# A change to a kernel

A Trainium2 kernel in raw Bass. Each change is traced through the code before it is run; then its result is given, and at the end why.

## The inputs

From the reference program:

~~~python
kernel_name = 'mk_vit_tower_cls_d1_tok_img512_r4_8c1fb7'
~~~

The reference program's inputs, by name, type and shape:

~~~text
x: float32 [32, 1, 128, 128]
cls_tok: float32 [1, 1, 128]
L0_tok_W1_w: float32 [128, 256]
L0_tok_W1_b: float32 [128]
L0_tok_W1_sw: float32 [128, 256]
L0_tok_W1_sb: float32 [128]
L0_tok_W2_w: float32 [128, 256]
L0_tok_W2_b: float32 [128]
L0_tok_W2_sw: float32 [128, 256]
L0_tok_W2_sb: float32 [128]
L0_tok_W3_w: float32 [128, 128]
L0_tok_W3_b: float32 [128]
L0_tok_eps_in1: float32 [256]
L0_tok_eps_out1: float32 [128]
L0_tok_eps_in2: float32 [256]
L0_tok_eps_out2: float32 [128]
L0_attn_Wq: float32 [128, 128]
L0_attn_bq: float32 [128]
L0_attn_Wk: float32 [128, 128]
L0_attn_bk: float32 [128]
L0_attn_Wv: float32 [128, 128]
L0_attn_bv: float32 [128]
L0_attn_Wo: float32 [128, 128]
L0_attn_bo: float32 [128]
L0_attn_rel_k: float32 [137, 16]
L0_attn_rel_v: float32 [137, 16]
L0_ffn_Wr: float32 [8, 128]
L0_ffn_br: float32 [8]
L0_ffn_W1: float32 [8, 128, 256]
L0_ffn_b1: float32 [8, 256]
L0_ffn_W2: float32 [8, 256, 128]
L0_ffn_b2: float32 [8, 128]
~~~

## The kernel

This version passes the check below. Parts that the changes do not touch are left out, as marked.

~~~python
from contextlib import ExitStack
import numpy as np
import concourse.bass as bass
from concourse import mybir
ALU = mybir.AluOpType
ACT = mybir.ActivationFunctionType
AX_X = mybir.AxisListType.X
F32 = mybir.dt.float32
F32R = mybir.dt.float32r
P = 128
IMG = 32
NPATCH = 64
PAIRS = IMG // 2
TOK = IMG * NPATCH
C = 128
PIX = 256
H, HD = 8, 16
PJ = H // 2
HALF = P // 2
QC = NPATCH + 1
# ... lines 21 to 29 left out
NT = PAIRS + 1
FB = ALL // 5
GROUPS = [range(4 * g, min(4 * g + 4, NT)) for g in range(5)]
LAST = [range(16, 17), range(0, 4), range(4, 8), range(8, 12), range(12, 14), range(14, 16)]
AHEAD = 4
K_ID, K_PE, K_E8, K_VM, K_E8T = 0, 128, 256, 384, 512
K_PM, K_HP, K_KP, K_PR, K_PRIO = 640, 644, 646, 648, 664
K_ALL = 672
V_B1, V_SB1, V_EO1, V_B2, V_SB2, V_EO2, V_BQ, V_BK, V_BV, V_FB1 = 0, 1, 2, 3, 4, 5, 6, 7, 8, 9
NVEC = V_FB1 + E * FH // P
M_W3, M_WR, M_RK, M_RV, M_XC = 0, 128, 136, 265, 330
# ... lines 41 to 46 stand in the diff
def constants():
    p = np.arange(P)[:, None]
    c = np.arange(P)[None, :]
    k = np.zeros((P, K_ALL), np.float32)
    k[:, K_ID:K_ID + P] = p == c
    pos = np.arange(NPATCH, dtype=np.float32)[:, None]
    div = np.exp(np.arange(0, C, 2, dtype=np.float32) * np.float32(-np.log(10000.0) / C))
    ang = pos * div
    pe = np.stack([np.sin(ang), np.cos(ang)], axis=-1).reshape(NPATCH, C)
    k[:, K_PE:K_PE + C] = np.concatenate([pe, pe], axis=0)
    k[:, K_E8:K_E8 + P] = p // HD == c % H
    k[:, K_VM:K_VM + P] = p % 2 == (c // HD) % 2
    k[:, K_E8T:K_E8T + P] = p % H == c // HD
    k[:, K_PM:K_PM + 2] = (p // 32) % 2 == np.arange(2)
    k[:, K_HP:K_HP + 2] = (p // HD) % 2 == np.arange(2)
    k[:, K_KP:K_KP + 2] = p // NPATCH == np.arange(2)
    k[:, K_PR:K_PR + PAIRS] = p // H == np.arange(PAIRS)
    k[:, K_PRIO:K_PRIO + E] = E - np.arange(E)[None, :]
    return k
def vit_kernel(nc, consts, x, cls_tok, W1_w, W1_b, W1_sw, W1_sb, W2_w, W2_b, W2_sw, W2_sb, W3_w, W3_b,
               eps_in1, eps_out1, eps_in2, eps_out2, Wq, bq, Wk, bk, Wv, bv, Wo, bo, rel_k, rel_v,
               Wr, br, fW1, fb1, fW2, fb2, out):
    with ExitStack() as ctx:
        def sb(name, cols, parts=P):
            return ctx.enter_context(nc.sbuf_tensor(name, [parts, cols], F32))
# ... lines 72 to 74 left out
        bank = [banks[:, 512 * i:512 * (i + 1)] for i in range(8)]
        kc = sb("kc", K_ALL)
        ident = kc[:, K_ID:K_ID + P]
        region_c = sb("region_c", PJ * IMG * QC)
        PT = region_c[:, :].rearrange("p (j b q) -> p j b q", j=PJ, b=IMG)
# ... lines 80 to 83 left out
        HB = region_d[:, :].rearrange("p (u s t) -> p u s t", u=2, s=2)
        pc_rep = region_d[:, 2 * TOK + 64:2 * TOK + 576].rearrange("p (u h d) -> p u h d", u=4, h=H)
        wprep = region_d[:, 0:1024].rearrange("p (w i) -> p w i", w=4)
        ei = region_d[:, 1024:1536]
        ei_root = region_d[:, 1536:2048]
        ei_sign = region_d[:, 2048:2560]
        wn = region_d[:, 2560:3072].rearrange("p (w i) -> p w i", w=2)
        rvd = region_d[:, 3072:3072 + QC * HD].rearrange("p (q d) -> p q d", q=QC)
        QT = sb("QT", ALL)
        xn2T = QT
        KT = sb("KT", NT * P)
# ... lines 95 to 105 stand in the diff
        OTc = OT[:, TOK:ALL]
        vbd = sb("vbd", IMG * C)
        VBD = vbd[:, :].rearrange("p (b c) -> p b c", b=IMG)
        RVBD = sb("RVBD", QC * 32)
        RV = RVBD[:, :].rearrange("p (q s d) -> p q s d", q=QC, s=2)
        stb = sb("stb", 1024)
        ST = [stb[:, 0:512], stb[:, 512:1024]]
        tmpx = sb("tmpx", 8 * QC)
        misc = sb("misc", M_ALL)
        W3T = misc[:, M_W3:M_W3 + C]
# ... lines 116 to 130 left out
        rel_rows = sb("rel_rows", 3 * C)
# ... lines 132 to 139 left out
        nb = sb("nb", 4)
        stats = sb("stats", NT * 6)
        mv = sb("mv", NT * 2)
        ve = sb("ve", NT)
        rstd = sb("rstd", NT)
        nmr = sb("nmr", NT)
        mhalf = sb("mhalf", 4)
        clsv = sb("clsv", 8)
        kcq = sb("kcq", NPATCH)
        vcq = sb("vcq", NPATCH)
# ... lines 150 to 156 stand in the diff
        ntop = sb("ntop", 4 * H)
# ... lines 158 to 164 stand in the diff
        combT = vbd[:, 0:5 * P]
        combP = vbd[:, 5 * P:10 * P]
        comb = combP.rearrange("p (t e) -> p t e", e=32)
        early = ExitStack()
        region_a = early.enter_context(nc.sbuf_tensor("region_a", [P, 8192], F32))
        xraw = region_a[:, 0:4096].rearrange("p (s n) -> p s n", s=2)
        xperm = region_a[:, 4096:8192]
        A2 = region_a[:, :].rearrange("p (j b q) -> p j b q", j=PJ, b=IMG)
        region_b = early.enter_context(nc.sbuf_tensor("region_b", [P, 4096], F32))
        xT = region_b[:, :].rearrange("p (r t) -> p r t", r=2)
        KM = region_b[:, :].rearrange("p (t s) -> p t s", s=2)
        early.close()
        w1_sb = sb("w1_sb", E * FH)
        w2_all = sb("w2_all", E * 2 * C)
        w2_sb = w2_all[:, :].rearrange("p (e s d) -> p e s d", e=E, s=2)
        w1_hi, w1_lo, x_hi, x_lo = (ctx.enter_context(nc.sbuf_tensor(n, [P, w], F32R)) for n, w in (
            ("w1_hi", E * FH), ("w1_lo", E * FH), ("x_hi", ALL), ("x_lo", ALL)))
        names = """d_const d_rows d_bias d_w1 d_w2 d_x0 d_x1 d_x2 d_small d_rel d_rvd d_attn d_ffn d_fw1 d_out d_out2 w1hi_ok w1_split
        xlo_ok xloD_ok xhi_ok vec_ps vecs_ok eo_act ei_act wn_ok wnT_ps wnT_okA wnT_ok cls_n misc_ps misc_ok nb_ok d_w0
# ... lines 184 to 190 stand in the diff
        S = {n: sem(n) for n in names}
        def chain(eng, name):
            n = [0]
            def link(ins):
                n[0] += 1
                ins.then_inc(S[name], 1)
                eng.wait_ge(S[name], n[0])
            return link
        UNITS = [(e, blk, s) for blk in range(5) for e in range(2) for s in range(2)]
        UNITS += [(e, blk, s) for e in range(2, E) for blk in range(5) for s in range(2)]
# ... lines 201 to 211 left out
            return AHEAD + 2 + c
        def out_done(u):
            return u + 1 if u < AHEAD else u - 1
        def out_bank(u):
            return 4 + u % 4
        def a2_bank(i, g):
            return (2, 4, 0, 2, 0, 2, 0, 2)[i] + g
        def group(p):
            return p // 2 if p < PAIRS - 2 else p - 7
        def closes(p):
# ... lines 222 to 229 stand in the diff
        @block.sync
        def _(sp_):
            xv = x.rearrange("(s b) o (i r) w -> s (b o i) (r w)", s=2, i=8)
            for half in range(2):
                sp_.dma_start(xraw[:, 0, half * 1024:(half + 1) * 1024],
                              xv[0, :, half * 1024:(half + 1) * 1024]).then_inc(S[f"d_x{half}"], 16)
            for r, b in ((V_EO1, eps_out1), (V_EO2, eps_out2), (V_B1, W1_b), (V_SB1, W1_sb), (V_B2, W2_b),
                         (V_SB2, W2_sb)):
                sp_.dma_start(rows[r:r + 1, :], b.unsqueeze(0)).then_inc(S["d_rows"], 16)
            for i, w in enumerate((W2_w, W2_sw)):
# ... lines 240 to 243 left out
            for par in range(2):
                src = bass.AP(tensor=rel_v.tensor, offset=rel_v.offset + 5 * HD, ap=[[HD, NPATCH], [1, QC * HD]])
                sp_.dma_start(region_d[NPATCH * par:NPATCH * par + NPATCH, 3072:3072 + QC * HD], src).then_inc(S["d_rvd"], 16)
# ... lines 247 to 249 left out
            sp_.wait_ge(S["st_ok"], 5)
# ... lines 251 to 253 left out
            sp_.wait_ge(S["st_ok"], 10)
            for f in range(4):
                sp_.dma_start(h0v[32 * f:32 * f + 32, :, :], oq[f]).then_inc(S["d_h0q"], 16)
            sp_.wait_ge(S["st_ok"], PAIRS)
# ... lines 258 to 260 left out
            for g, tiles in enumerate(LAST[1:], 1):
                sp_.wait_ge(S["acc_ok"], out_done(out_expert(E - 1, g)))
                tt = slice(tiles[0], tiles[-1] + 1)
# ... lines 264 to 267 left out
        def _(pool):
# ... lines 269 to 271 left out
            for r, b in ((V_BQ, bq), (V_BK, bk), (V_BV, bv)):
                g.dma_start(rows[r:r + 1, :], b.unsqueeze(0)).then_inc(S["d_bias"], 16)
            g.dma_start(clsr[0:IMG, :], cls_tok.rearrange("a b c -> (a b) c").to_broadcast([IMG, C]))\
                .then_inc(S["d_cls"], 16)
            g.dma_start(w3[:, :], W3_w).then_inc(S["d_w3"], 16)
            g.dma_start(rel_rows[:, 0:C].rearrange("p (h d) -> p h d", h=H),
                        relk8[4:132].to_broadcast([P, H, HD])).then_inc(S["d_rel"], 16)
            g.dma_start(rel_rows[0:1, C:2 * C].rearrange("p (h d) -> p h d", h=H),
                        relk8[132:133].to_broadcast([1, H, HD])).then_inc(S["d_rel"], 16)
            g.dma_start(rel_rows[0:65, 2 * C:3 * C].rearrange("p (h d) -> p h d", h=H),
                        relv8[4:69].to_broadcast([65, H, HD])).then_inc(S["d_rel"], 16)
            g.dma_start(wr[0:E, :], Wr).then_inc(S["d_rel"], 16)
            g.dma_start(posb[:, :], W3_b.unsqueeze(0).to_broadcast([P, C])).then_inc(S["d_small"], 16)
            g.dma_start(bob[:, :], bo.unsqueeze(0).to_broadcast([P, C])).then_inc(S["d_small"], 16)
            g.dma_start(brb[:, :], br.unsqueeze(0).to_broadcast([P, E])).then_inc(S["d_small"], 16)
# ... lines 287 to 291 left out
            g.tensor_tensor(clsn[0:1, 2:3], clsn[0:1, 1:2], mhalf[0:1, 0:1], ALU.pow).then_inc(S["rstd_c"], 1)
            bb = [P, BLK // NPATCH, NPATCH]
# ... lines 294 to 297 left out
            def class_key(n):
                b = slice(n * BLK, (n + 1) * BLK)
# ... lines 300 to 306 left out
                g.tensor_tensor(tc_[:, b].rearrange("p (b q) -> p b q", q=NPATCH),
                                QT[:, b].rearrange("p (b q) -> p b q", q=NPATCH),
                                kcq[:, :].unsqueeze(1).to_broadcast(bb), ALU.mult).then_inc(S["tc_ok"], 1)
# ... lines 310 to 314 left out
            for n in range(NBLK):
                hv = h0[:, n * BLK:(n + 1) * BLK].rearrange("p (t c) -> p t c", c=C)
                ins = g.tensor_tensor(hv, hv, bob[:, :].unsqueeze(1).to_broadcast([P, TPB, C]), ALU.add)
# ... lines 318 to 320 left out
            def difference(p):
                n, slots, cols = members(p)
                pool.wait_ge(S["top_ok"], p + 1)
                if p >= 4:
                    pool.wait_ge(S["pc_ok"], group(p - 4) + 1)
                g.tensor_tensor(SPc[:, slots], ntop[:, cols].rearrange("p (n h) -> p n h", h=H),
                                nSc[:, (p - n + 1) * H:(p + 1) * H].rearrange("p (n h) -> p n h", h=H), ALU.subtract)\
                    .then_inc(S["dc_ok"], 1)
            def class_share(p):
                n, slots, cols = members(p)
                pool.wait_ge(S["r_ok"], group(p) + 1)
# ... lines 332 to 338 stand in the diff
                g.tensor_tensor(ev, ev, rv, ALU.mult).then_inc(S["pn_ok"], 1)
            def repeat(u):
                pool.wait_ge(S["pc_ok"], group(2 * u + 1) + 1)
                if u >= 2:
                    pool.wait_ge(S["pcT_ps"], u - 1)
                g.tensor_copy(pc_rep[:, 2 * (u % 2):2 * (u % 2) + 2, :, :].rearrange("p r h d -> p (r h) d"),
                              PcA[:, 16 * u:16 * u + 16].unsqueeze(2).to_broadcast([P, 16, HD]))\
# ... lines 346 to 372 stand in the diff
                m, w = (P, TPB) if n < NBLK else (IMG, 1)
                t = slice(n * TPB, n * TPB + w)
                pool.wait_ge(S["ve2_ok"], n + 1)
                g.tensor_tensor(rstd[0:m, t], ve[0:m, t], mhalf[0:m, 0:w], ALU.pow).then_inc(S["rstd2_ok"], 1)
                if n < 3:
                    pool.wait_ge(S["rstd2_ok"], n + 1)
                    pool.wait_ge(S["nm_ok"], n + 1)
                    g.tensor_tensor(nmr[0:m, t], nmr[0:m, t], rstd[0:m, t], ALU.mult).then_inc(S["nmr_ok"], 1)
            deviation2(0)
            deviation2(1)
# ... lines 383 to 386 left out
        def _(act):
            a = nc.scalar
            link = chain(act, "act_c")
            a.dma_start(kc[:, :], consts).then_inc(S["d_const"], 16)
            for i, v in enumerate((eps_in1, eps_in2)):
                a.dma_start(ei[:, i * PIX:(i + 1) * PIX], v.unsqueeze(0).to_broadcast([P, PIX]))\
                    .then_inc(S["d_w1"], 16)
            def evac_xT(t):
                act.wait_ge(S["xT_ps"], t + 1)
                s, r, jh = t // 4, (t // 2) % 2, t % 2
                dst = xT[:, r, s * 1024:(s + 1) * 1024].rearrange("p (m g j) -> p g m j", g=2, j=4)[:, jh]
                a.activation(dst, bank[t % 2][:, :].rearrange("p (j m) -> p m j", j=4), ACT.Copy)\
                    .then_inc(S["xT_evA"], 1)
            def mish(n):
                b = slice(n * BLK, (n + 1) * BLK)
# ... lines 402 to 405 left out
            def root_sign(i):
                b = slice(i * PIX, (i + 1) * PIX)
# ... lines 408 to 433 left out
            def evac_xn(n):
                b = slice(n * BLK, (n + 1) * BLK)
                act.wait_ge(S["xnT_ps"], n + 1)
                a.activation(xnT[:, b], bank[2 + n % 2][:, :], ACT.Copy).then_inc(S["xnT_ok"], 1)
            def evac_qk(n):
                b = slice(n * BLK, (n + 1) * BLK)
# ... lines 440 to 445 left out
            def evac_v(n):
# ... lines 447 to 449 left out
                for b2 in range(2):
                    for s in range(2):
                        last = a.activation(
                            VBD[NPATCH * s:NPATCH * (s + 1), 8 * n + b2:8 * n + 8:2, :]
                            .rearrange("p r (j s d) -> p r j s d", s=2, d=HD)[:, :, :, s],
                            bank[n % 2][NPATCH * b2:NPATCH * (b2 + 1), :]
# ... lines 456 to 465 left out
            for i in range(8):
                act.wait_ge(S["a2_ps"], i + 1)
                a.activation(A2[:, 0:2, :, 8 * i:8 * i + 8].rearrange("p j b q -> p (j b) q"),
                             bank[a2_bank(i, 0)].rearrange("p (q m) -> p m q", q=8), ACT.Copy)\
                    .then_inc(S["a2_evA"], 1)
                if i == 1:
                    act.wait_ge(S["q0z_ok"], 1)
                    a.activation(q0w[:, 24:32], kc[:, K_E8:K_E8 + H], ACT.Copy, scale=clsv[:, 0:1])\
                        .then_inc(S["q0_ok"], 1)
                    a.activation(q0r, kc[:, K_E8:K_E8 + 32], ACT.Copy, scale=clsv[:, 0:1]).then_inc(S["q0_ok"], 1)
            for i in range(1, PAIRS + 1):
                if i == 4:
                    act.wait_ge(S["cx_ok"], 1)
# ... lines 479 to 490 stand in the diff
                last.then_inc(S["e_ok"], 1)
                if closes(p):
                    n, slots, cols = members(p)
                    act.wait_ge(S["dc_ok"], group(p) + 1)
                    a.activation(SPc[:, slots], SPc[:, slots], ACT.Exp).then_inc(S["ec_ok"], 1)
            a.preload_act_table_set("gelu_and_others")
            act.wait_ge(S["d_fw1"], 16)
            a.activation(w1_hi[:, :], w1_sb[:, :], ACT.Copy).then_inc(S["w1hi_ok"], 1)
            def evac_x2(n):
                m = BLK if n < NBLK else IMG
# ... lines 501 to 552 left out
            for g, tiles in enumerate(LAST[1:], 1):
                act.wait_ge(S["acc_ok"], out_done(out_expert(E - 1, g)))
                tt = slice(tiles[0], tiles[-1] + 1)
# ... lines 556 to 559 left out
        def _(dve):
            v = nc.vector
            link = chain(dve, "dve_c")
            def mark(ins):
                marks[0] += 1
                ins.then_inc(S["dve_m"], 1)
                return marks[0]
            def after(n):
                dve.wait_ge(S["dve_m"], n)
# ... lines 569 to 575 left out
            def evac_xT(t):
                dve.wait_ge(S["xT_ps"], t + 1)
                s, r, jh = t // 4, (t // 2) % 2, t % 2
                dst = xT[:, r, s * 1024:(s + 1) * 1024].rearrange("p (m g j) -> p g m j", g=2, j=4)[:, jh]
                v.tensor_copy(dst, bank[t % 2][:, :].rearrange("p (j m) -> p m j", j=4)).then_inc(S["xT_evD"], 1)
# ... lines 581 to 586 left out
            v.tensor_tensor(ei[:, 0:PIX], ei_root[:, 0:PIX], ei_sign[:, 0:PIX], ALU.mult)
            dve.wait_ge(S["eo_act"], 2)
            link(v.tensor_tensor(eo[:, 6:8], eo[:, 2:4], eo[:, 4:6], ALU.mult))
            for w in range(2):
                dve.wait_ge(S["d_w2" if w else "d_w0"], 32)
                if w == 1:
                    evac_xT(3)
                    dve.wait_ge(S["ei_act"], 4)
                    link(v.tensor_tensor(ei[:, PIX:2 * PIX], ei_root[:, PIX:2 * PIX], ei_sign[:, PIX:2 * PIX],
                                         ALU.mult))
                link(v.scalar_tensor_tensor(wn[:, w, :], wprep[:, 2 * w + 1, :], eo[:, 6 + w:7 + w],
                                            ei[:, w * PIX:(w + 1) * PIX], op0=ALU.mult, op1=ALU.mult))
                v.tensor_tensor(wn[:, w, :], wn[:, w, :], wprep[:, 2 * w, :], ALU.add).then_inc(S["wn_ok"], 1)
            link(v.tensor_tensor(nb[:, 2:4], vecs[:, V_SB1:V_SB2 + 1:3], eo[:, 6:8], ALU.mult))
# ... lines 601 to 610 left out
            dve.wait_ge(S["rstd_c"], 1)
            link(v.tensor_copy(sml[0:1, 0:1], clsn[0:1, 2:3]))
            v.tensor_scalar(clsn[0:1, :], clsr[0:1, :], mv[0:1, 0:1], sml[0:1, 0:1], ALU.subtract, ALU.mult)\
# ... lines 614 to 616 left out
            for s in range(2):
                v.tensor_scalar(RV[:, :, s, :], rvd, kc[:, K_KP + s:K_KP + s + 1], None, ALU.mult)
            dve.wait_ge(S["d_small"], 112)
            link(v.tensor_tensor(posb[:, :], posb[:, :], kc[:, K_PE:K_PE + C], ALU.add))
            def inner(n):
                b = slice(n * BLK, (n + 1) * BLK)
                dve.wait_ge(S["in_ps"], n + 1)
                dve.wait_ge(S["gate_ok"], n + 1)
                v.scalar_tensor_tensor(xi[:, b], bank[IN_BANKS[n]][:, :], nb[:, 1:2], gate[:, b], op0=ALU.add,
                                       op1=ALU.mult).then_inc(S["xi_ok"], 1)
            def embed(n):
                b = slice(n * BLK, (n + 1) * BLK)
                dve.wait_ge(S["y_ps"], n + 1)
                v.tensor_tensor(h0[:, b].rearrange("p (t c) -> p t c", c=C),
                                bank[Y_BANKS[n]][:, :].rearrange("p (t c) -> p t c", c=C),
                                posb[:, :].unsqueeze(1).to_broadcast([P, TPB, C]), ALU.add)\
# ... lines 633 to 635 left out
            def moments(src, n, w, m, done):
# ... lines 637 to 643 left out
                if done == "ve2_ok" and n < 3:
                    v.tensor_scalar(nmr[0:m, n * TPB:n * TPB + w], both[:, :, 0], -1.0, None, ALU.mult)\
# ... lines 646 to 648 left out
            def normalise(src, n, w, m, wait, done, read, count):
# ... lines 650 to 652 left out
                for i in range(w):
                    t = n * TPB + i
                    last = v.tensor_scalar(ST[n % 2][0:m, i * C:(i + 1) * C], src[0:m, t * C:(t + 1) * C],
                                           mv[0:m, 2 * t:2 * t + 1], rstd[0:m, t:t + 1], ALU.subtract, ALU.mult)
                last.then_inc(S[done], 1)
            def masked_queries(n):
                b = slice(n * BLK, (n + 1) * BLK)
                dve.wait_ge(S["QT_ok"], n + 1)
                for j in range(2):
                    last = v.tensor_scalar(QPf[:, j, b], QT[:, b], kc[:, K_PM + j:K_PM + j + 1], None, ALU.mult)
                last.then_inc(S["QP_ok"], 1)
            def masked_keys(n):
                b = slice(n * BLK, (n + 1) * BLK)
                dve.wait_ge(S["KT_ok"], n + 1)
                for s in range(2):
                    last = v.tensor_scalar(KM[:, b, s], KT[:, b], kc[:, K_HP + s:K_HP + s + 1], None, ALU.mult)
# ... lines 669 to 673 left out
            for s in range(2):
                v.tensor_scalar(RKB[:, :, s], relkT, kc[:, K_HP + s:K_HP + s + 1], None, ALU.mult)\
# ... lines 676 to 680 left out
            link(v.tensor_tensor(clsv[:, 4:5], clsv[:, 3:4], clsv[:, 0:1], ALU.mult))
# ... lines 682 to 715 left out
            def add(p):
                dve.wait_ge(S["s1_ps"], p + 1)
# ... lines 718 to 720 left out
                if p >= 2:
                    dve.wait_ge(S["s_ps"], p - 1)
                v.tensor_tensor(ST[p % 2].rearrange("p (g j m) -> p g j m", g=2, j=2),
                                banks[:, 0:1024].rearrange("p (g h j m) -> p g h j m", g=2, h=2, j=2)[:, :, 0],
                                A2[:, :, 2 * p:2 * p + 2, :].rearrange("p (g j) b q -> p g j (b q)", g=2), ALU.add)\
                    .then_inc(S["st_ok"], 1)
            def softmax(p, r, new, u):
                if r is not None and closes(r):
                    n, slots, cols = members(r)
                    dve.wait_ge(S["ec_ok"], group(r) + 1)
                    if r >= 4:
                        dve.wait_ge(S["pn_ok"], r - 3)
# ... lines 733 to 740 stand in the diff
                    dve.wait_ge(S["s_ps"], p + 1)
                    most = mark(v.tensor_reduce(top[:, o].rearrange("p (j s) -> p j s", j=PJ),
                                                bank[2 + p % 2][:, :].rearrange("p (j k s) -> p j s k", j=PJ, s=2),
                                                axis=AX_X, op=ALU.max))
                    after(most)
                    if p >= 4:
                        dve.wait_ge(S["e_ok"], p - 3)
# ... lines 748 to 753 stand in the diff
                    class_key(u)
                if new is not None:
                    add(new)
            def probs(p):
                dve.wait_ge(S["pt_ps"], p + 1)
                v.tensor_copy(PT[:, :, 2 * p:2 * p + 2, 0:NPATCH],
                              bank[4 + p % 2][:, :].rearrange("p (j b q) -> p j b q", j=PJ, b=2)).then_inc(S["pt_ok"], 1)
            m2, c00, r2 = sml[:, 2:4], sml[:, 4:5], sml[:, 6:8]
            def class_scores():
                dve.wait_ge(S["c0_ps"], 1)
# ... lines 764 to 767 left out
                v.tensor_tensor(cv[:, :, 0:NPATCH], cps, m2.unsqueeze(2).to_broadcast([P, 2, NPATCH]), ALU.subtract)
                v.tensor_scalar(cv[:, :, NPATCH], m2, -1.0, c00, ALU.mult, ALU.add).then_inc(S["cx_ok"], 1)
            def class_probs():
                dve.wait_ge(S["cexp_ok"], 1)
                link(v.tensor_reduce(r2, cv, axis=AX_X, op=ALU.add))
                v.reciprocal(sml[:, 8:10], r2).then_inc(S["cr_ok"], 1)
            def class_turned():
                dve.wait_ge(S["p0T_ps"], 1)
                for s in range(2):
                    hs = slice(NPATCH * s, NPATCH * (s + 1))
                    last = v.tensor_copy(PT[hs, :, :, NPATCH].rearrange("p j (r b) -> p j r b", b=2),
                                         bank[6][hs, 0:256].rearrange("p (b r j s) -> p j r b s", b=2, r=PAIRS, j=PJ)
                                         [:, :, :, :, s])
                last.then_inc(S["ptc_ok"], 1)
            v.memset(tmpx[:, :].rearrange("p (n q) -> p n q", q=QC)[:, :, NPATCH], 0.0)
# ... lines 783 to 785 left out
            link(v.tensor_scalar(nSc[:, :], Sc[:, :], -SCALE, None, ALU.mult))
            def outputs(u):
                dve.wait_ge(S["w1_ps"], u + 1)
                o = bank[6 + u % 2][:, 0:4 * QC].rearrange("p (b q) -> p b q", b=4)
                dve.wait_ge(S["pcx_ok"], u + 1)
                v.scalar_tensor_tensor(OT[:, :].rearrange("p (q b) -> p q b", b=IMG)[:, :, 4 * u:4 * u + 4]
                                       .rearrange("p q b -> p b q"), o,
                                       vecs[:, V_BV:V_BV + 1], own(u), op0=ALU.add, op1=ALU.add).then_inc(S["w1_ev"], 1)
            def own(u):
                return tmpx[:, 4 * QC * (u % 2):4 * QC * (u % 2) + 4 * QC].rearrange("p (b q) -> p b q", q=QC)
            def class_key(u):
                if u == 0:
                    dve.wait_ge(S["cb_ok"], 1)
                dve.wait_ge(S["pcT_ps"], u + 1)
                if u >= 2:
                    dve.wait_ge(S["w1_ev"], u - 1)
# ... lines 802 to 827 stand in the diff
                o = OT[:, n * BLK:(n + 1) * BLK]
                v.tensor_tensor(o, bank[REL_BANKS[n]][:, :], o, ALU.add).then_inc(S["o_ok"], 1)
            def attended_class():
                dve.wait_ge(S["w2_ps"], 5)
                link(v.tensor_tensor(OTc, bank[4][:, 0:IMG], OTc, ALU.add))
                v.scalar_tensor_tensor(OTc, bank[4][:, IMG:2 * IMG], clsv[:, 5:6], OTc, op0=ALU.mult,
                                       op1=ALU.add).then_inc(S["oc_ok"], 1)
            def residual(n):
                if n < NBLK:
                    dve.wait_ge(S["d_h0q"], 64)
                    dve.wait_ge(S["op_ps"], n + 1)
                    b = slice(n * BLK, (n + 1) * BLK)
# ... lines 840 to 846 left out
            def low(n):
                b = slice(n * BLK, n * BLK + (BLK if n < NBLK else IMG))
# ... lines 849 to 881 left out
            prio = kc[:, K_PRIO:K_PRIO + E].unsqueeze(1).to_broadcast(full)
            def over(r):
                return r.unsqueeze(2).to_broadcast(full)
# ... lines 885 to 888 left out
            v.tensor_tensor(lv[:, 0:PAIRS, :], lp[:, 0:PAIRS, :],
                            brb[:, :].unsqueeze(1).to_broadcast([P, PAIRS, E]), ALU.add)
# ... lines 891 to 895 left out
            link(v.reciprocal(rs_[:, NT:2 * NT], m1))
            link(v.tensor_tensor(ra, lv, over(rs_[:, NT:2 * NT]), ALU.mult))
            link(v.tensor_reduce(m1, ra, axis=AX_X, op=ALU.max))
            link(v.tensor_tensor(rb, ra, over(m1), ALU.is_equal))
            link(v.tensor_tensor(rb, rb, prio, ALU.mult))
            link(v.tensor_reduce(m1, rb, axis=AX_X, op=ALU.max))
            link(v.tensor_tensor(rb, rb, over(m1), ALU.is_equal))
            link(v.scalar_tensor_tensor(rc, rb, -2.0, ra, op0=ALU.mult, op1=ALU.add))
            link(v.tensor_reduce(m1, rc, axis=AX_X, op=ALU.max))
            link(v.tensor_tensor(rc, rc, over(m1), ALU.is_equal))
            link(v.tensor_tensor(rc, rc, prio, ALU.mult))
# ... lines 907 to 909 left out
            v.tensor_tensor(cb, ra, rd, ALU.mult).then_inc(S["comb_ok"], 1)
# ... lines 911 to 920 left out
            for e in range(E):
                for g, tiles in enumerate(groups(e)):
# ... lines 923 to 933 left out
                    for i, t in enumerate(tiles):
                        m = P if t < PAIRS else IMG
                        last = v.scalar_tensor_tensor(acc[0:m, t, :], bank[out_bank(u)][0:m, i * C:(i + 1) * C],
                                                      comb[0:m, t, e:e + 1], acc[0:m, t, :],
                                                      op0=ALU.mult, op1=ALU.add)
                    last.then_inc(S["acc_ok"], 1)
        @block.tensor
        def _(pe):
            t_ = nc.tensor
            def mm(o, l, r, start=True, stop=True):
                return t_.matmul(o, l, r, start=start, stop=stop)
            def patches(t):
# ... lines 946 to 949 left out
                for j in range(4):
                    src = (2 * s + r) * 1024 + (4 * jh + j) * P
                    last = t_.transpose(bank[t % 2][:, j * P:(j + 1) * P], xperm[:, src:src + P], ident)
                last.then_inc(S["xT_ps"], 1)
            def embed1(w, n):
                b = slice(n * BLK, (n + 1) * BLK)
# ... lines 956 to 964 left out
            def keep_warm(times, spare=7):
                for _ in range(times):
                    mm(bank[spare][:, 0:P], ident, ident)
# ... lines 968 to 973 left out
            t_.transpose(bank[2][:, 0:NVEC], rows[0:NVEC, :], ident[0:NVEC, 0:NVEC]).then_inc(S["vec_ps"], 1)
# ... lines 975 to 977 left out
            def turn_weights(w):
                pe.wait_ge(S["wn_ok"], w + 1)
                for r in range(2):
                    last = t_.transpose(bank[3][:, (2 * w + r) * P:(2 * w + r + 1) * P],
                                        wn[:, w, r * P:(r + 1) * P], ident)
# ... lines 983 to 997 left out
            t_.transpose(o[:, M_W3:M_W3 + C], w3[:, :], ident)
            t_.transpose(o[:, M_WR:M_WR + E], wr[0:E, :], ident[0:E, 0:E])
            t_.transpose(o[:, M_RK:M_RK + P], rel_rows[:, 0:C], ident)
            t_.transpose(o[:, M_RK + P:M_RK + P + 1], rel_rows[0:1, C:2 * C], ident[0:1, 0:1])
            t_.transpose(o[:, M_RV:M_RV + 65], rel_rows[0:65, 2 * C:3 * C], ident[0:65, 0:65])
            t_.transpose(o[:, M_XC:M_XC + 1], clsn[0:1, :], ident[0:1, 0:1]).then_inc(S["misc_ps"], 1)
# ... lines 1004 to 1017 left out
            def turn1(n):
# ... lines 1019 to 1025 left out
                for i in range(TPB):
                    last = t_.transpose(bank[2 + n % 2][:, i * P:(i + 1) * P], ST[n % 2][:, i * C:(i + 1) * C], ident)
                last.then_inc(S["xnT_ps"], 1)
            def queries_keys(n):
                b = slice(n * BLK, (n + 1) * BLK)
# ... lines 1031 to 1071 left out
            def turn_cls(n):
                pe.wait_ge(S["tc_ok"], n + 1)
                for i in range(TPB):
                    t = n * TPB + i
                    last = t_.transpose(bank[4 + n][:, i * P:(i + 1) * P], tc_[:, t * P:(t + 1) * P], ident)
# ... lines 1077 to 1082 left out
            for i in range(8):
# ... lines 1084 to 1088 left out
                for q8 in range(8):
                    q = 8 * i + q8
                    for g in range(2):
                        r = slice(HALF * g, HALF * (g + 1))
# ... lines 1093 to 1100 left out
            def scores(p):
# ... lines 1102 to 1105 left out
                else:
                    pe.wait_ge(S["st_ok"], p)
                if p >= 6 and p % 2 == 0:
                    turn_pc((p - 6) // 2)
                for b2 in range(2):
                    im = 2 * p + b2
                    for g in range(2):
                        r = slice(HALF * g, HALF * (g + 1))
                        o = bank[g][:, 0:256].rearrange("p (j b q) -> p j b q", j=2, b=2)
                        last = mm(o[:, :, b2, :],
                                  KM[r, im * NPATCH:(im + 1) * NPATCH, :].rearrange("p t s -> p (t s)"), QP[r, :, im, :])
                last.then_inc(S["s1_ps"], 1)
            def turn_scores(p):
                pe.wait_ge(S["st_ok"], p + 1)
                if p >= 2:
                    pe.wait_ge(S["top_ok"], p - 1)
                    pe.wait_ge(S["e_ok"], p - 1)
                for j in range(PJ):
                    last = t_.transpose(bank[2 + p % 2][:, j * P:(j + 1) * P], ST[p % 2][:, j * P:(j + 1) * P], ident)
                last.then_inc(S["s_ps"], 1)
            def class_products(i):
# ... lines 1127 to 1129 left out
                for g in range(4):
                    r = 4 * g + i
                    mm(bank[7][32 * g:32 * g + 32, 0:P], q0w[:, 24 - H * i:56 - H * i], KT[:, r * P:(r + 1) * P],
                       i == 0, False)
            def turn_probs(p):
                pe.wait_ge(S["pn_ok"], p + 1)
                if p == PAIRS - 1:
                    pe.wait_ge(S["half_ok"], 1)
                if p >= 2:
                    pe.wait_ge(S["pt_ok"], p - 1)
# ... lines 1140 to 1146 stand in the diff
                pe.wait_ge(S["pt_ok"], p + 1)
                if p == 0:
                    pe.wait_ge(S["ptc_ok"], 1)
                if u >= 2:
                    pe.wait_ge(S["w1_ev"], u - 1)
                for b2 in range(2):
                    im = 2 * p + b2
                    c0 = (im % 4) * QC
                    for j in range(PJ):
                        last = mm(bank[6 + u % 2][32 * j:32 * j + 32, c0:c0 + QC], VBD[:, im, 32 * j:32 * j + 32],
                                  PT[:, j, im, :])
                if p % 2 == 1:
                    last.then_inc(S["w1_ps"], 1)
            def turn_pc(u):
                pe.wait_ge(S["rep_ok"], u + 1)
                if u >= 2:
                    pe.wait_ge(S["pcx_ok"], u - 1)
                for i in range(2):
                    last = t_.transpose(bank[u % 2][:, 256 + i * P:256 + (i + 1) * P],
                                        pc_rep[:, 2 * (u % 2) + i, :, :].rearrange("p h d -> p (h d)"), ident)
# ... lines 1167 to 1173 stand in the diff
                    scores(p + 1)
                if p < 2:
                    class_products(2 * p)
                    class_products(2 * p + 1)
                if p == 1:
                    for g in range(4):
                        mm(bank[7][32 * g:32 * g + 32, 0:P], q0r,
                           relkT[:, 65:129].unsqueeze(1).to_broadcast([P, 2, NPATCH]), False, True)
                    mm(bank[7][:, P:P + 1], kc[:, K_E8:K_E8 + P], clsv[:, 4:5]).then_inc(S["c0_ps"], 1)
                if PAIRS <= p < PAIRS + 2:
# ... lines 1184 to 1200 stand in the diff
                    pe.wait_ge(S["w1_ev"], 8)
                if n == 3:
                    pe.wait_ge(S["pcx_ok"], 8)
                for i in part:
                    q = 16 * n + i
                    for j in range(PJ):
                        last = mm(bank[REL_BANKS[n]][32 * j:32 * j + 32, i * IMG:(i + 1) * IMG],
                                  RVBD[:, 32 * (63 - q):32 * (63 - q) + 32], PT[:, j, :, q])
# ... lines 1209 to 1214 stand in the diff
                              PT[:, j, :, NPATCH])
                last.then_inc(S["w2_ps"], 1)
            def project(n):
                pe.wait_ge(S["o_ok"], n + 1)
                if n == 0:
                    pe.wait_ge(S["pcx_ok"], 8)
                for i in range(TPB):
                    t = n * TPB + i
                    last = mm(bank[OP_BANKS[n]][:, i * C:(i + 1) * C], OT[:, t * P:(t + 1) * P], wo)
                last.then_inc(S["op_ps"], 1)
            def turn2(n):
# ... lines 1226 to 1228 left out
                for i in range(TPB if n < 4 else 1):
                    m = P if n < 4 else IMG
                    last = t_.transpose(bank[7][:, i * P:i * P + m], ST[n % 2][0:m, i * C:(i + 1) * C], ident[0:m, 0:m])
                last.then_inc(S["x2T_ps"], 1)
            def up(e, blk):
                for s in range(2):
# ... lines 1235 to 1237 left out
                    w = slice(e * FH + s * P, e * FH + (s + 1) * P)
                    t = slice(blk * FB, (blk + 1) * FB)
# ... lines 1240 to 1312 left out
            def base(c, g, m=P):
                r = slice(32 * c, 32 * c + E)
# ... lines 1315 to 1327 left out
            for g in range(4):
                t_.transpose(bank[out_bank(AHEAD)][:, g * P:(g + 1) * P], combP[:, g * P:(g + 1) * P], ident)
            t_.transpose(bank[out_bank(AHEAD + 1)][0:IMG, 0:IMG], combP[0:IMG, 4 * P:4 * P + IMG], ident[0:IMG, 0:IMG])\
# ... lines 1331 to 1371 left out
~~~

## The check

Each version is built for the chip and then run in the instruction-level simulator with its race detector on. The run must end, and the outputs must be finite and agree with the reference within bounds. A version can fail by a data race, a semaphore race, a deadlock, NaN or inf, wrong values, a read of memory that it has not written, or a refusal by the build. The simulator fills memory that was never written with NaN and refuses most reads of bytes that still belong to an earlier tile.

## Change 1, to the kernel above

~~~diff
--- before.py
+++ after.py
@@ -41,6 +41,7 @@
 M_ALL = 331
 IN_BANKS = (6, 7, 0, 1)
 Y_BANKS = (3, 5, 4, 5)
+RING = 5
 OP_BANKS = (1, 2, 3, 5)
 REL_BANKS = (4, 5, 6, 0)
 CLS = 128 + M_ALL
@@ -95,11 +96,12 @@
         acc = KT[:, :].rearrange("p (t c) -> p t c", t=NT)
         h0 = sb("h0", TOK)
         h0v = h0[:, :].rearrange("p (t c) -> p t c", c=C)
-        region_e = sb("region_e", 4 * 520)
+        region_e = sb("region_e", RING * 512)
         xi = region_e
         tc_ = region_e
-        SP = [region_e[:, 520 * i:520 * i + 520] for i in range(4)]
-        SPc = region_e[:, :].rearrange("p (n c) -> p n c", n=4)[:, :, 512:520]
+        SP = [region_e[:, 512 * i:512 * i + 512] for i in range(RING)]
+        spc = sb("spc", 4 * H)
+        SPc = spc[:, :].rearrange("p (n h) -> p n h", h=H)
         xnT = sb("xnT", ALL)
         OT = xnT
         OTq = OT[:, :].rearrange("p (q b) -> p q b", b=IMG)
@@ -150,7 +152,7 @@
         Sc = sb("Sc", PAIRS * H)
         cx = sb("cx", 2 * QC)
         cv = cx[:, :].rearrange("p (b k) -> p b k", b=2)
-        p0d = sb("p0d", 4 * NPATCH)
+        p0d = rel_rows[:, 0:4 * NPATCH]
         sml = sb("sml", 16)
         p0x = sb("p0x", IMG)
         top = sb("top", 2 * H)
@@ -158,7 +160,7 @@
         esum = sb("esum", 4 * H)
         rsum = sb("rsum", 4 * H)
         nSc = sb("nSc", PAIRS * H)
-        PcA = sb("PcA", PAIRS * H)
+        PcA = rel_rows[:, 4 * NPATCH:4 * NPATCH + PAIRS * H]
         lg = sb("lg", NT * E)
         rt = sb("rt", 4 * NT * E)
         rs_ = sb("rs_", 2 * NT)
@@ -184,7 +186,7 @@
         d_cls d_w3 xperm_ok xT_ps xT_evA xT_evD g_ps gate_ok  in_ps xi_ok y_ps h0_ok ve_ok
         rstd_ok xn_ok xnT_ps xnT_ok vz_ok q_ps k_ps v_ps QT_ok KT_ok QP_ok KM_ok VBD_ok cls_ps clsv_ok a2_ps
         a2_evA a2_evD kcq_ok tc_ok q0z_ok q0_ok tcT_ps tc_red c0_ps cx_ok cexp_ok p0d_ok p0T_ps ptc_ok pc_m ve_c
-        rstd_c s1_ps st_ok s_ps top_ok dc_ok e_ok ec_ok cr_ok r_ok half_ok pn_ok pc_ok pt_ps pt_ok w1_ps w1_ev rep_ok pcT_ps pcx_ok
+        rstd_c s1_ps st_ok s_ps top_ok dc_ok e_ok ec_ok cr_ok p0x_ok r_ok half_ok pn_ok pc_ok pt_ps pt_ok w1_ps w1_ev rep_ok pcT_ps pcx_ok
         w2_ps o_ok oc_ok op_ps opc_ps h1_ok h1a_ok h1c_ok ve2_ok rstd2_ok xn2_ok x2T_ps x2T_ok  lg_ps
         lg_ok lexp_ok comb_ok cT_ps cT_ok base_ps acc_ok h_ps gelu_ok y2_ps cz_ok lz_ok cb_ok xn2D_ok h0o_ok d_h0s d_h0q nm_ok nmr_ok relkb_ok dve_c dve_m act_c
         pool_c""".split()
@@ -222,8 +224,8 @@
             return p % 2 == 1 or p >= PAIRS - 2
         def members(p):
             n = 2 if p < PAIRS - 2 else 1
-            first = (p - n + 1) % 4
-            return n, slice(first, first + n), slice(H * first, H * (first + n))
+            c = (p - n + 1) % 4
+            return n, slice(c, c + n), slice(H * c, H * (c + n))
         block = ctx.enter_context(nc.Block())
         relk8 = rel_k.unsqueeze(1)
         relv8 = rel_v.unsqueeze(1)
@@ -332,7 +334,7 @@
                 g.tensor_tensor(PcA[:, (p - n + 1) * H:(p + 1) * H].rearrange("p (n h) -> p n h", h=H), SPc[:, slots],
                                 rsum[:, cols].rearrange("p (n h) -> p n h", h=H), ALU.mult).then_inc(S["pc_ok"], 1)
             def normalised(p):
-                e_, r_ = SP[p % 4], rsum[:, H * (p % 4):H * (p % 4) + H]
+                e_, r_ = SP[p % RING], rsum[:, H * (p % 4):H * (p % 4) + H]
                 js = PJ if p < PAIRS - 1 else PJ // 2
                 ev = e_[:, 0:P * js].rearrange("p (j s k) -> p j s k", j=js, s=2)
                 rv = r_[:, 0:2 * js].rearrange("p (j s) -> p j s", j=js).unsqueeze(3).to_broadcast([P, js, 2, NPATCH])
@@ -346,27 +348,36 @@
                     .then_inc(S["rep_ok"], 1)
             def class_probs():
                 pool.wait_ge(S["cr_ok"], 1)
-                link(g.tensor_tensor(sml[:, 10:12], cv[:, :, NPATCH], sml[:, 8:10], ALU.mult))
-                g.tensor_tensor(p0x[:, :].rearrange("p (r b) -> p r b", b=2),
-                                kc[:, K_PR:K_PR + PAIRS].unsqueeze(2).to_broadcast([P, PAIRS, 2]),
-                                sml[:, 10:12].unsqueeze(1).to_broadcast([P, PAIRS, 2]), ALU.mult)
                 g.tensor_tensor(p0d[:, :].rearrange("p (b s k) -> p b s k", b=2, s=2),
                                 cv[:, :, 0:NPATCH].unsqueeze(2).to_broadcast([P, 2, 2, NPATCH]),
                                 sml[:, 8:10].unsqueeze(2).unsqueeze(3).to_broadcast([P, 2, 2, NPATCH]), ALU.mult)\
                     .then_inc(S["p0d_ok"], 1)
+            def class_share_all():
+                link(g.tensor_tensor(sml[:, 10:12], cv[:, :, NPATCH], sml[:, 8:10], ALU.mult))
+                g.tensor_tensor(p0x[:, :].rearrange("p (r b) -> p r b", b=2),
+                                kc[:, K_PR:K_PR + PAIRS].unsqueeze(2).to_broadcast([P, PAIRS, 2]),
+                                sml[:, 10:12].unsqueeze(1).to_broadcast([P, PAIRS, 2]), ALU.mult)\
+                    .then_inc(S["p0x_ok"], 1)
             for p in range(PAIRS + 2):
                 r = p - 2
-                if r >= 0 and closes(r):
+                if 0 <= r < PAIRS - 2 and closes(r):
                     class_share(r)
-                    normalised(r - 1 if r < PAIRS - 2 else r)
+                    normalised(r - 1)
                 if p < PAIRS and closes(p):
                     difference(p)
-                if 0 <= r < PAIRS - 2 and closes(r):
+                if p >= 4 and p % 2 == 0:
+                    if p < PAIRS:
+                        pool.wait_ge(S["top_ok"], p + 1)
+                    normalised(p - 3)
+                    repeat((p - 4) // 2)
+                if r >= PAIRS - 2:
+                    class_share(r)
                     normalised(r)
-                if p >= 3 and p % 2 == 1:
-                    repeat((p - 3) // 2)
-                if p == 3:
+                if p == 4:
                     class_probs()
+                if p == 7:
+                    class_share_all()
+            repeat(PAIRS // 2 - 1)
             pool.wait_ge(S["w1hi_ok"], 1)
             g.tensor_tensor(w1_lo[:, :], w1_sb[:, :], w1_hi[:, :].bitcast(F32), ALU.subtract).then_inc(S["w1_split"], 1)
             def deviation2(n):
@@ -479,12 +490,13 @@
                     a.activation(cx[:, :], cx[:, :], ACT.Exp, scale=SCALE).then_inc(S["cexp_ok"], 1)
                 p = i - 1
                 act.wait_ge(S["top_ok"], p + 1)
+                if p >= RING:
+                    act.wait_ge(S["pt_ps"], p - RING + 1)
                 if p >= 4:
-                    act.wait_ge(S["pt_ps"], p - 3)
                     act.wait_ge(S["r_ok"], group(p - 4) + 1)
                 o = H * (p % 4)
                 src = bank[2 + p % 2][:, :].rearrange("p (j k s) -> p j s k", j=PJ, s=2)
-                dst = SP[p % 4][:, 0:512].rearrange("p (j s k) -> p j s k", j=PJ, s=2)
+                dst = SP[p % RING][:, 0:512].rearrange("p (j s k) -> p j s k", j=PJ, s=2)
                 for h in range(H):
                     last = a.activation(dst[:, h // 2, h % 2], src[:, h // 2, h % 2], ACT.Exp, scale=SCALE,
                                         bias=ntop[:, o + h:o + h + 1], accum_out=esum[:, o + h:o + h + 1])
@@ -733,8 +745,7 @@
                         dve.wait_ge(S["pc_ok"], group(r - 4) + 1)
                     total = v.tensor_tensor(esum[:, cols].rearrange("p (n h) -> p n h", h=H),
                                             esum[:, cols].rearrange("p (n h) -> p n h", h=H), SPc[:, slots], ALU.add)
-                    after(mark(total))
-                    v.reciprocal(rsum[:, cols], esum[:, cols]).then_inc(S["r_ok"], 1)
+                    total = mark(total)
                 if p is not None:
                     o = slice(H * (p % 2), H * (p % 2) + H)
                     o4 = slice(H * (p % 4), H * (p % 4) + H)
@@ -748,6 +759,9 @@
                         dve.wait_ge(S["dc_ok"], group(p - 4) + 1)
                     v.scalar_tensor_tensor(ntop[:, o4], top[:, o], -SCALE, nSc[:, p * H:(p + 1) * H], op0=ALU.mult,
                                            op1=ALU.min).then_inc(S["top_ok"], 1)
+                if r is not None and closes(r):
+                    after(total)
+                    v.reciprocal(rsum[:, cols], esum[:, cols]).then_inc(S["r_ok"], 1)
                 if u is not None:
                     if new is not None:
                         dve.wait_ge(S["s1_ps"], new + 1)
@@ -802,26 +816,28 @@
                 v.tensor_tensor(own(u)[:, :, 0:NPATCH], bank[u % 2][:, 256:512].rearrange("p (b q) -> p b q", q=NPATCH),
                                 vcq[:, :].unsqueeze(1).to_broadcast([P, 4, NPATCH]), ALU.mult)\
                     .then_inc(S["pcx_ok"], 1)
-            for p in range(PAIRS + 6):
+            for p in range(PAIRS + 7):
+                if PAIRS <= p < PAIRS + 4:
+                    probs(p - 4)
                 softmax(p if p < PAIRS else None, p - 2 if 0 <= p - 2 < PAIRS else None,
                         p + 1 if p + 1 < PAIRS else None, (p - 5) // 2 if 5 <= p < 20 and p % 2 == 1 else None)
                 if p == PAIRS + 1:
                     dve.wait_ge(S["r_ok"], group(PAIRS - 1) + 1)
                     js = PJ // 2
-                    ev = SP[(PAIRS - 1) % 4][:, P * js:512].rearrange("p (j s k) -> p j s k", j=js, s=2)
+                    ev = SP[(PAIRS - 1) % RING][:, P * js:512].rearrange("p (j s k) -> p j s k", j=js, s=2)
                     rv = rsum[:, H * ((PAIRS - 1) % 4) + 2 * js:H * ((PAIRS - 1) % 4) + H]\
                         .rearrange("p (j s) -> p j s", j=js).unsqueeze(3).to_broadcast([P, js, 2, NPATCH])
                     v.tensor_tensor(ev, ev, rv, ALU.mult).then_inc(S["half_ok"], 1)
-                if 3 <= p < PAIRS + 3:
-                    probs(p - 3)
+                if p == 6:
+                    class_turned()
+                if 4 <= p < PAIRS:
+                    probs(p - 4)
                 if p == 2:
                     class_scores()
                 if p == 3:
                     class_probs()
-                if p == 5:
-                    class_turned()
-                if p >= 6 and p % 2 == 1:
-                    outputs((p - 7) // 2)
+                if p >= 8 and p % 2 == 0:
+                    outputs((p - 8) // 2)
             dve.wait_ge(S["w1_ev"], 8)
             def attended(n):
                 dve.wait_ge(S["w2_ps"], n + 1)
@@ -1140,7 +1156,7 @@
                 elif p == 0:
                     pe.wait_ge(S["tc_red"], 2)
                 for j in range(PJ):
-                    last = t_.transpose(bank[4 + p % 2][:, j * P:(j + 1) * P], SP[p % 4][:, j * P:(j + 1) * P], ident)
+                    last = t_.transpose(bank[4 + p % 2][:, j * P:(j + 1) * P], SP[p % RING][:, j * P:(j + 1) * P], ident)
                 last.then_inc(S["pt_ps"], 1)
             def values(p):
                 u = p // 2
@@ -1167,7 +1183,7 @@
                 last.then_inc(S["pcT_ps"], 1)
             scores(0)
             turn_cls(3)
-            for p in range(PAIRS + 5):
+            for p in range(PAIRS + 6):
                 if p < PAIRS:
                     turn_scores(p)
                 if p + 1 < PAIRS:
@@ -1184,17 +1200,17 @@
                     if p == PAIRS:
                         pe.wait_ge(S["pcx_ok"], 5)
                     keep_warm(5 if p == PAIRS else 3, spare=0)
-                if p >= PAIRS - 1 and p % 2 == 1:
+                if PAIRS - 1 <= p < PAIRS + 4 and p % 2 == 1:
                     turn_pc((p - 5) // 2)
-                if 0 <= p - 3 < PAIRS:
-                    turn_probs(p - 3)
-                if p == 4:
+                if 0 <= p - 4 < PAIRS:
+                    turn_probs(p - 4)
+                if p == 5:
                     pe.wait_ge(S["p0d_ok"], 1)
                     for b2 in range(2):
                         last = t_.transpose(bank[6][:, b2 * P:(b2 + 1) * P], p0d[:, b2 * P:(b2 + 1) * P], ident)
                     last.then_inc(S["p0T_ps"], 1)
-                if p >= 5:
-                    values(p - 5)
+                if p >= 6:
+                    values(p - 6)
             pe.wait_ge(S["pt_ok"], PAIRS)
             def relative(n, part):
                 if n == 2:
@@ -1209,6 +1225,7 @@
                 if 15 in part:
                     last.then_inc(S["w2_ps"], 1)
             def relative_class():
+                pe.wait_ge(S["p0x_ok"], 1)
                 mm(bank[4][:, IMG:2 * IMG], kc[:, K_E8T:K_E8T + P], p0x[:, :])
                 for j in range(PJ):
                     last = mm(bank[4][32 * j:32 * j + 32, 0:IMG], RVBD[:, 32 * NPATCH:32 * NPATCH + 32],
~~~

### Trace

1. The hunks, in order.
 - `RING = 5` is a new constant.
 - `region_e` goes from 2080 to 2560 columns. `SP` becomes five 512-column slots, and `SPc` moves to a new `spc` of 32 columns.
 - `p0d` and `PcA` become views of `rel_rows`: columns 0:256 and 256:384.
 - Semaphore `p0x_ok` is added.
 - `members` renames a local.
 - Pool: `normalised` uses `p % RING`, the `p0x` write moves to `class_share_all`, and the loop is reordered.
 - ACT: the `pt_ps` wait and the slot change.
 - DVE: the reciprocal moves behind the `top_ok` write; `probs`, `class_turned` and `outputs` come one trip later; the loop is 23 trips.
 - PE: `turn_probs(p - 4)`, `p0T` at trip 5, `values(p - 6)`, 22 trips, and a `p0x_ok` wait.

2. Views and space. `rel_rows` has 3*128 = 384 columns, and 256 + 16*8 = 384, so both views fit and do not overlap. Growth is 480 + 32 - 256 - 128 = 128 columns, or 512 bytes per partition. Several allocations are left out, so the total cannot be formed. `xi` and `tc_` use columns 0:2048 of `region_e`, which still holds them. `SPc` is [P, 4, 8], and `SPc[:, slots]` keeps the shape of `ntop[:, cols]` split as n, h.

3. Can Pool overwrite `rel_rows` while PE still transposes it? The readers are the transposes ending in `misc_ps`. `p0d` is written after `cr_ok`, behind `cexp_ok`, `cx_ok` and `c0_ps`, a PE increment issued after them. `PcA` is first written after `r_ok` 1, behind `ec_ok`, `top_ok` and `s_ps`, also later on PE. The Trainium skill's TensorE page states that matmuls start and end in program order. The printed uses are clear.

4. Pool order, run by hand.
 - p=1: difference(1). p=3: share(1), normalised(0), difference(3).
 - p=4: waits `top_ok` 5, then normalised(1), repeat(0), class_probs.
 - p=5: share(3), normalised(2), difference(5). p=6: normalised(3), repeat(1). p=7: share(5), normalised(4), difference(7), class_share_all.
 - p=14: difference(14), normalised(11), repeat(5). p=15: share(13), normalised(12), difference(15).
 - p=16: normalised(13), repeat(6), share(14), normalised(14). p=17: share(15), normalised(15). Then repeat(7).
 Every `normalised` 0 to 15 occurs once in order, so `pn_ok` p + 1 means tile p. The `pc_ok` count ends at 9, which repeat(7) needs (`group(15) + 1` = 9).

5. The ring. Does ACT overwrite a slot still in use? exp(p) writes `SP[p % 5]`, whose last user is p-5. `act.wait_ge(S["pt_ps"], p - RING + 1)` at p=5 waits for 1, that is turn_probs(0); at p=15, for 11, that is turn_probs(10). turn_probs waits for `pn_ok` first, so Pool's in-place product is covered too. Slot 4 (2048:2560) has no `tc_` bytes. Slots 0 to 3 hold `tc_` until turn_cls(3), which PE issues ahead of turn_scores(0) and so of `s_ps` 1. Closed.

6. `esum`, `rsum`, `ntop` and `spc` keep four slots while the lag grew. DVE's total for r waits `pn_ok` r-3, so normalised(r-4) is done: r=5 needs 2, r=15 needs 12 (normalised(11), same slot 3). The `pc_ok` wait covers share's read of `rsum`. exp(p) still waits `r_ok` of group(p-4), incremented by the reciprocal that reads `esum` last. difference waits `pc_ok` of group(p-4) before rewriting `SPc`: difference(14) needs 6, given by share(11).

7. The moved reciprocal. `total = mark(total)` stores a count, and `after(total)` waits for it before `v.reciprocal`. When p is present, `after(most)` already waits for one more on the same engine, whose queue is FIFO. `cols` is not rebound. With p None (trips 16, 17), `after(total)` alone does the work. Does the later `r_ok` make a cycle? On DVE trip 7, `r_ok` 3 now needs `s_ps` 8. turn_scores(7) needs `st_ok` 8 (trip 6), `e_ok` 6 and, ahead of it on PE, turn_probs(2) and values(0). exp(5) needs `r_ok` 1 and `pt_ps` 1. normalised(2) needs `r_ok` 2 from trip 5. values(0) needs `ptc_ok` from trip 6. All lie earlier.

8. The first trips of the class path. scores(6), at PE trip 5, calls turn_pc(0), which needs `rep_ok` 1: Pool p=4, behind `top_ok` 5 from DVE trip 4 and `r_ok` 1 from trip 3. class_key(0), DVE trip 5, then finds `pcT_ps` 1. `p0d_ok` comes from Pool p=4 after `cr_ok` (DVE trip 3). PE transposes at trip 5, DVE's class_turned reads at trip 6, and values(0) waits for `ptc_ok` at PE trip 6 after turn_probs(2) was issued, so probs(2) on DVE is not starved.

9. A middle trip. scores(10), PE trip 9, needs `rep_ok` 3: repeat(2) at Pool p=8, waiting `top_ok` 9, which needs turn_scores(8) at PE trip 8. No cycle. class_key(2), DVE trip 9, waits `w1_ev` 1: outputs(0) ran at trip 8, after values(1) at PE trip 7. `own(0)` is therefore read before rewriting. values(4), PE trip 10, also waits `w1_ev` 1.

10. The tail.
 - DVE trip 16: probs(12) needs turn_probs(12), PE trip 16, needing `pn_ok` 13, Pool p=15, `r_ok` 7 from trip 15.
 - Trip 17: probs(13) needs turn_probs(13), needing normalised(13), which Pool now places ahead of share(14), and turn_pc(6), needing repeat(6). Then `r_ok` 9 and `half_ok`.
 - Trip 18: probs(14), outputs(5). Trip 19: probs(15) needs turn_probs(15), behind turn_pc(7), which needs repeat(7) after normalised(15); all have `r_ok` 9 by then.
 - class_key(7) needs `w1_ev` 6, from trip 18. values(15) is PE trip 21; outputs(7) is DVE trip 22. Counts end at 8 and 16.
 turn_pc stays at trips 15, 17, 19 (u = 5, 6, 7).

11. PSUM banks. With `new` present, class_key waits `s1_ps` new+1, and the next scores waits for the add that follows it on DVE. keep_warm in bank 0 at PE trip 16 waits `pcx_ok` 5, so class_key(4) has left bank 0; trip 17's precedes turn_pc(6). Banks 4 and 5 alternate under `pt_ok` p-1 against probs, and banks 6 and 7 under `w1_ev`. No bank is entered by two engines unordered.

12. `p0x`. Formerly `p0d_ok` followed its write; now `class_share_all` writes it at p=7 with `p0x_ok`, and `relative_class` waits for 1 before the matmul. The `sml[:, 10:12]` product is linked ahead of its reader. `cv` has no later writer in the printed lines.

13. Weighing. No access was found unordered, and no cycle in the first, middle or last trips. The riskiest new access is exp(p) into the five-slot ring, closed by `p - RING + 1` on `pt_ps`. What remains is the unformed space total, with 512 more bytes, and left-out uses of `rel_rows`. The forecast is that the version passes.

Verdict before the run: it passes the check (chance of passing: 85 in 100).

### Result

The version passed the check. It also gave the right result on a Trainium2 chip.

## Why change 1 passed

A near version deadlocked:

~~~text
DeadlockException: Deadlock detected!
simulate(): machine quiescent with 18 timeline(s) still parked — deadlock:
  core 0 I-1288: parked on SemWait { wait: SyncWait { sync_type: semaphore, id: 193, ant_name: Some("pt_ps"), wait_mode: sem_ge_imm, wait_value: Some(15), wait_reg: None }, receive_overhead_ns: 7 }
  core 0 I-234: parked on SemWait { wait: SyncWait { sync_type: semaphore, id: 192, ant_name: Some("pc_ok"), wait_mode: sem_ge_imm, wait_value: Some(9), wait_reg: None }, receive_overhead_ns: 8 }
[cut]
~~~

From that version to this one:

~~~diff
--- before.py
+++ after.py
@@ -371,4 +371,7 @@
                     normalised(p - 3)
                     repeat((p - 4) // 2)
+                if r >= PAIRS - 2:
+                    class_share(r)
+                    normalised(r)
                 if p == 4:
                     class_probs()
@@ -1198,5 +1201,5 @@
                         pe.wait_ge(S["pcx_ok"], 5)
                     keep_warm(5 if p == PAIRS else 3, spare=0)
-                if p >= PAIRS - 1 and p % 2 == 1:
+                if PAIRS - 1 <= p < PAIRS + 4 and p % 2 == 1:
                     turn_pc((p - 5) // 2)
                 if 0 <= p - 4 < PAIRS:
~~~

The easiest place to break is the Pool loop's end. The last two pairs close alone, so `repeat(7)` waits `pc_ok` for `group(15) + 1` = 9, and tiles 14 and 15 need `pn_ok` 15 and 16. The lines that keep this right are `if r >= PAIRS - 2:` with `class_share(r)` and `normalised(r)`.

The near version lacks them. Its shares run only for 1, 3, ..., 13, so `pc_ok` ends at 7; I-234, parked on `pc_ok` 9, is likely `repeat(7)`. Its `pn_ok` ends at 14, so `turn_probs(14)` cannot start and `pt_ps` ends at 14. I-1288, parked on `pt_ps` 15, is likely `probs(14)`, the only printed wait with that value. The rule comes from the code and the message: a wait for a count that no instruction brings never ends.

The second hunk closes another hang, which that run did not reach. With 22 trips on PE, the old condition also calls `turn_pc(8)` at trip 21, waiting `rep_ok` 9, while `repeat` runs eight times. The bound `PAIRS + 4` stops at trip 19. With the first hunk alone: not run.

Elsewhere, `p - RING + 1` on `pt_ps` holds the five-slot ring, and `p0x_ok` the moved `p0x` write.

The trace in hindsight. Step 4 decided it, counting sixteen `normalised` calls and `pc_ok` to 9; step 10 added `turn_pc` at trips 15, 17 and 19. 

Step 11 is thin: "banks 6 and 7 under `w1_ev`" holds only from u = 2. Before that, `ptc_ok` covers bank 6, and `pt_ok` 3, from a later DVE trip than `class_scores`, covers the printed use of bank 7.

Step 13 named the ring as the riskiest access, while the near version broke at the tail. Steps 2, 3 and 12 rested partly on left-out lines. The build settles the space total; the passing check, with its race detector, found no conflict over `rel_rows`, and the chip run gave the right result.

To carry over. When a software-pipelined loop is delayed by a trip and its last items close singly, count each semaphore's increments to the end against the largest wait on it. Also recheck every open-ended trip condition against the longer loop.
